# A change to a kernel

A Trainium2 kernel in Tile. Each change is traced through the code before it is run; then its result is given, and at the end why.

## The inputs

From the reference program:

~~~python
kernel_name = 'mk_gnn_preln_d1_gnn_r16_673c24'
~~~

The reference program's inputs, by name, type and shape:

~~~text
x: float32 [1024, 512]
src: int32 [16384]
dst: int32 [16384]
L0_gnn_cond: float32 [16, 256, 512]
L0_gnn_bn_w: float32 [512]
L0_gnn_bn_b: float32 [512]
L0_gnn_gcn_in_w: float32 [512, 512]
L0_gnn_gcn_in_b: float32 [512]
L0_gnn_gcn_out_w: float32 [512, 512]
L0_gnn_gcn_out_b: float32 [512]
L0_gnn_Wq: float32 [4, 512, 512]
L0_gnn_Wk: float32 [4, 512, 512]
L0_gnn_Wv: float32 [4, 512, 512]
L0_gnn_Wo: float32 [4, 512, 512]
L0_gnn_ln2_w: float32 [4, 512]
L0_gnn_ln2_b: float32 [4, 512]
L0_gnn_ln3_w: float32 [4, 512]
L0_gnn_ln3_b: float32 [4, 512]
L0_gnn_geglu_w: float32 [4, 512, 4096]
L0_gnn_geglu_b: float32 [4, 4096]
L0_gnn_ffo_w: float32 [4, 2048, 512]
L0_gnn_ffo_b: float32 [4, 512]
~~~

## The kernel

This version passes the check below. Parts that the changes do not touch are left out, as marked.

~~~python
from contextlib import ExitStack, contextmanager, nullcontext
import concourse.bass as bass
import concourse.tile as tile
from concourse import mybir
from concourse.masks import make_identity
from concourse._compat import with_exitstack
F32 = mybir.dt.float32
F16 = mybir.dt.float16
BF16 = mybir.dt.bfloat16
F32R = mybir.dt.float32r
I32 = mybir.dt.int32
AF = mybir.ActivationFunctionType
OP = mybir.AluOpType
AX = mybir.AxisListType
P = 128
EPS = 1e-5
RSQRT_SEED = float(0x5F3759DF)
TINY = 2.0 ** -12
INWARD = 1.0 - 2.0 ** -13
# ... lines 20 to 46 left out
):
    nc = tc.nc
    pin = tc.keep_in_program_order
    N, D = x.shape
    E = src.shape[0]
    BS, M, DC = cond.shape
    L = Wq.shape[0]
    DFF = ffo_w.shape[1]
    H = 8
    DH = D // H
    NB = N // P
    KC = D // P
    HP = H // 2
    ET = E // P
# ... lines 61 to 69 left out
    rows = ctx.enter_context(tc.tile_pool(name="rows", bufs=1))
    small = ctx.enter_context(tc.tile_pool(name="small", bufs=4))
    dram = ctx.enter_context(tc.tile_pool(name="dram", bufs=1, space=bass.MemoryType.DRAM))
    psum = ctx.enter_context(tc.tile_pool(name="psum", bufs=8, space=bass.MemoryType.PSUM))
    @contextmanager
    def waiting_for(ins, engine):
        traced = nc.cur_bb.bb.instructions
        n = len(traced)
        yield
        for i in traced[n:]:
            if i.engine == engine:
                tc.add_manual_dep(i, ins.ins.name, mybir.DependencyInfo(
                    mybir.DependencyClass.Sync, mybir.DependencyReason.DATA))
    @contextmanager
    def in_order(engine):
        traced = nc.cur_bb.bb.instructions
        n = len(traced)
        before = next((i for i in reversed(traced) if i.engine == engine), None)
        yield
        for i in traced[n:]:
            if i.engine == engine:
                if before is not None:
                    tc.add_manual_dep(i, before.name, mybir.DependencyInfo(
                        mybir.DependencyClass.NoSync, mybir.DependencyReason.DATA))
                before = i
    def bank(name):
        return psum.tile([P, 512], F32, tag="bank", name=name)
    def t512(name, dtype=F32):
        return work.tile([P, 512], dtype, tag="t512", name=name)
    def slot(name):
        return slots.tile([P, 2, 512], F32, tag="slot", name=name)
    def slots_of(n, name):
        return [slot(f"{name}_{i}") for i in range(n)]
# ... lines 103 to 123 left out
        rsqrt.first = nc.vector.tensor_scalar(v, var, float(eps), None, OP.add)
# ... lines 125 to 149 left out
    def scaled(xts, mv, rstd, name, to=None):
        xns = []
        for i, xt in enumerate(xts):
            xn = to[i] if to else t512(f"xn_{name}_{i}")
            scaled.last = nc.vector.tensor_scalar(xn, xt, mv[:, 2 * i:2 * i + 1],
                                                  rstd[:, i:i + 1], OP.subtract, OP.mult)
            xns.append(xn)
# ... lines 157 to 159 left out
    def transposed(t, name, each=lambda ins: ins):
        pt = bank(f"tr_{name}")
        for k in range(4):
            transposed.last = each(nc.tensor.transpose(pt[:, k * P:(k + 1) * P],
# ... lines 164 to 170 left out
    gcols = const.tile([P, L * 2 * DFF // P], F32, name="gcols")
    dinv = const.tile([P, NB], F32, name="dinv")
    x_mean = const.tile([P, 2, NB], F32, name="x_mean")
    x_root, x_shift = (const.tile([P, NB], F32, name=n) for n in ("x_root", "x_shift"))
    c_dram = dram.tile([NB, P, NB, P], F32, name="c_dram")
    dinv_dram = dram.tile([NB, P], F32, name="dinv_dram")
    left_dram = dram.tile([NB, P, N], F32, name="left_dram")
    LN2W, LN2B, LN3W, LN3B = (i * L * KC for i in range(4))
    BNW = 4 * L * KC
    BNB = BNW + KC
    hall = hpool.tile([P, NB, D], F32, name="hall")
    h = [hall[:, nb, :] for nb in range(NB)]
    base_dram = dram.tile([NB, P, D], F32, name="base_dram")
    cond_dram = dram.tile([NG, P, 4 * 512], F32, name="cond_dram")
    f_dram = dram.tile([2, DFF // P, P, 2, 256], F32, name="f_dram")
    def sums_of_b(t, b11, b12, b21, b22, t1, t2, t4, t_last=None):
        t.tensor_tensor(t1, b12, b11, OP.subtract)
        t.tensor_tensor(b12, b22, b12, OP.subtract)
        t.tensor_tensor(t2, b22, t1, OP.subtract)
        return (t_last or t).tensor_tensor(t4, b21, t2, OP.subtract)
    def sums_of_a(t, a11, a12, a21, a22, s1, s2, s4):
        t.tensor_tensor(s1, a21, a22, OP.add)
        t.tensor_tensor(a21, a11, a21, OP.subtract)
        t.tensor_tensor(s2, s1, a11, OP.subtract)
        return t.tensor_tensor(s4, a12, s2, OP.subtract)
    def halves_of(t):
        return t.rearrange("p (a b) -> p a b", a=2)
    def turn_cond(g, by=(0, 1), each=lambda ins: ins):
        t = slots_of(2, f"ct_0_{g}")
        for i, ctile in enumerate(raw_conds.pop(g)):
            pt = four(transposed(ctile, f"cond_{g}_{i}", each))
            for k in range(2):
                to, of = t[k][:, :, i * P:(i + 1) * P], pt[:, 2 * k:2 * k + 2, :]
                if by[k]:
                    nc.vector.tensor_copy(to, of)
                else:
                    nc.scalar.copy(to, of)
# ... lines 208 to 220 left out
    def load_cond(l, g):
        if g < NG:
            raw_x[l, g] = slots_of(2, f"ct_{l}_{g}")
# ... lines 224 to 226 left out
    left = None
    def blocks_of_w(w):
        return [w[k][:, :, d * M:(d + 1) * M] for d in range(2) for k in range(2)]
    def multiply(to, left, right, cols_of, start, each=lambda ins: ins):
        for n, (l0, l1, r0, r1) in enumerate(cols_of):
            at = to if len(cols_of) == 1 else to[:, n * (r1 - r0):(n + 1) * (r1 - r0)]
            for k in range(2):
                each(nc.tensor.matmul(at, left[:, k, l0:l1], right[:, k, r0:r1],
                                      start=start and n == 0 and k == 0,
                                      stop=n == len(cols_of) - 1 and k == 1,
                                      skip_group_check=True))
    def twelve_bits(t):
        return t.bitcast(F32R)
    def left_parts(x, name, t=None):
        parts = [slots_of(len(x), f"{n}_{name}") for n in ("ah", "al", "as")]
# ... lines 242 to 251 left out
    def right_parts(x, name, room=None):
        parts = [slots_of(len(x), f"{n}_{name}") for n in ("bh", "bl", "bs")]
# ... lines 254 to 267 left out
    def split_cond(l, g):
        if g < NG:
            if l == 0:
                save_cond(g)
            conds[g] = left_parts(raw_x.pop((l, g)), f"c_{l}_{g}")
    conds = {}
    def plain(to, left, c, right, of=range(KC)):
# ... lines 275 to 277 left out
    class Twelve:
        def __init__(self, name, left, c, right, to, by):
            self.name, self.left, self.c, self.right = name, left, c, right
            self.to, self.by = to, by
        def multiply(self, which, start, stop):
            left, right = self.left[which], self.right[which]
            for k in range(KC):
                pin(nc.tensor.matmul(self.bank,
                                     twelve_bits(left[k // 2])[:, k % 2,
                                                               self.c * P:(self.c + 1) * P],
                                     twelve_bits(right[k // 2])[:, k % 2, :],
                                     start=start and k == 0, stop=stop and k == KC - 1,
                                     skip_group_check=True))
        def begin(self):
            self.bank = bank(self.name)
            self.multiply(0, True, False)
            self.multiply(1, False, True)
            nc.scalar.mul(self.bank, self.bank, 1.0 + TINY)
        def end(self):
            self.multiply(2, False, True)
            if self.by:
                nc.vector.tensor_copy(self.to(), self.bank)
            else:
                nc.scalar.copy(self.to(), self.bank)
    def staggered(units, beside):
        for i, u in enumerate(units):
            u.begin()
            if i:
                units[i - 1].end()
            if i in beside:
                beside[i]()
        units[-1].end()
    def blocks_in(kept, g, name):
        def block(c):
            def to():
                if g not in kept:
                    kept[g] = slots_of(2, name)
                return kept[g][c // 2][:, c % 2, :]
            return to
        return block
    def keys(l, g, wk, n=0, by=(0, 1)):
        to = blocks_in(kTs, g, f"kT_{l}_{g}")
        return [Twelve(f"k_{l}_{g}_{c}", wk, c, conds[g], to(c), by[c % 2]) for c in range(n, KC)]
    def values(l, g, wv, n=0, by=(0, 1)):
        to = blocks_in(vs, g, f"v_{l}_{g}")
# ... lines 323 to 326 left out
    gp = graph.enter_context(tc.tile_pool(name="graph", bufs=1))
# ... lines 328 to 332 left out
    for nb in range(NB):
# ... lines 334 to 361 left out
    first = gp.tile([P, 2], F32, name="first")
# ... lines 363 to 368 left out
    high = gp.tile([ET, P], F32, name="high")
# ... lines 370 to 401 left out
    (_, load_act, load_pe, load_dve, _), (unsorted,) = nc.values_load_multi_w_load_instructions(total_out, min_val=0,
                                                                   max_val=2 * P)
# ... lines 404 to 411 left out
    for nb, xn in enumerate(scaled(xb, mean, root, "x", xb)):
        with tc.issue_after(cond_turned.ins):
            pt = transposed(xn, f"x{nb}")
        c0 = (nb % 4) * P
# ... lines 416 to 441 left out
    def project_steps(nb, hT, w, name, emit):
        ph = bank(f"hw_{name}_{nb}")
        c0 = (nb % 4) * P
# ... lines 445 to 451 left out
        for _ in project_steps(*args):
# ... lines 453 to 471 left out
        degrees.last = nc.tensor.matmul(pdeg[:, d:d + 1], of_d, ones, start=True, stop=True,
                                        skip_group_check=True)
# ... lines 474 to 516 left out
    def count_any():
        pe = bank("edges_any")
        for i, of in enumerate((edges_f[:, 2, :], high)):
# ... lines 520 to 525 left out
        for quarter in range(4):
            of = [bank(f"ca_{quarter}_{s}") for s in range(4)]
            n0 = quarter * 2 * P
            for t in range(ET):
                low = low_hot(t, f"la_{quarter}_{t}")
                for s in range(NB):
# ... lines 532 to 535 left out
                    c0 = s % 2 * 2 * P
# ... lines 537 to 539 left out
            for q in range(2):
                d = 2 * quarter + q
                c0 = (d % 2 * 2 + q) * P
# ... lines 543 to 592 left out
        for _ in steps:
# ... lines 594 to 606 left out
    with waiting_for(rsqrt.first, mybir.EngineType.PE):
# ... lines 608 to 610 left out
    def aggregate(parts, name, emit):
        for ds in [(0, 1), *((d,) for d in range(2, NB))]:
# ... lines 613 to 619 left out
            for d, to in zip(ds, pa):
                emit(d, to)
    def aggregate_turned(pa, counts, parts, sources, half, stop):
        for k in range(KC):
            for s in sources:
                for i, part in enumerate(parts):
                    nc.tensor.matmul(pa[k], part[s][:, k * P:(k + 1) * P],
                                     counts[s][:, half * 512:(half + 1) * 512],
                                     start=s == 0 and i == 0,
                                     stop=stop and s == sources[-1] and i == 1,
                                     skip_group_check=True)
            yield k
    def add_left_turned(left, rows, pas):
        for d in range(NB):
            nc.sync.dma_start(left.rearrange("p a b -> p (a b)"), left_dram[d])
            c0 = d % 4 * P
            for k in range(KC):
                for part in rows:
                    for s in range(NB):
                        nc.tensor.matmul(pas[d // 4][k][:, c0:c0 + P],
                                         part[s][:, k * P:(k + 1) * P], by_sources(left)[:, s, :],
                                         start=False, stop=False, skip_group_check=True)
    graph.close()
    parts_pool = graph.enter_context(tc.tile_pool(name="parts", bufs=NB))
    high_rows = [parts_pool.tile([P, 512], F32, tag="high", name=f"high_{nb}") for nb in range(NB)]
    parts_in = of_twelve_bits(high_rows), of_twelve_bits(rows_of("hs_low"))
    for nb in range(NB):
        own, hi = hs_in[nb], high_rows[nb]
        if nb == NB - 1:
            nc.scalar.mul(own, own, root[:, nb:nb + 1])
            nc.scalar.copy(parts_in[0][nb], own)
            last_low = nc.gpsimd.tensor_tensor(parts_in[1][nb], own, hi, OP.subtract)
        else:
            nc.scalar.mul(parts_in[0][nb], own, root[:, nb:nb + 1])
            nc.vector.scalar_tensor_tensor(parts_in[1][nb], own, root[:, nb:nb + 1], hi,
                                           OP.mult, OP.subtract)
    nc.gpsimd.tensor_copy(dinv, root)
    def into_h(d, pa):
        nc.vector.scalar_tensor_tensor(h[d], pa, root[:, d:d + 1], h[d], OP.mult, OP.add)
    def acc_tile(name):
        return accs.tile([P, 512], F32, tag="acc", name=name)
    def turn(xn, to_halves, c0, wcol, bcol, name, by=(0, 1), each=lambda ins: ins):
        pt = transposed(xn, name, each)
        for k in range(KC):
            to = to_halves[k // 2][:, k % 2, c0:c0 + P]
            of = pt[:, k * P:(k + 1) * P]
            w, b = cols[:, wcol + k:wcol + k + 1], cols[:, bcol + k:bcol + k + 1]
            if by[k % 2]:
# ... lines 668 to 679 stand in the diff
        banks = [bank(f"sc_{l}_{g}_{u}") for u in range(4)]
        for c2 in range(2):
            for a in range(2):
                for j in range(2):
                    pj = slice(j * DH, (j + 1) * DH)
                    for b in range(2):
                        pin(nc.tensor.matmul(
                            banks[2 * c2 + j][b * NPG:(b + 1) * NPG, a * M:(a + 1) * M],
                            qT[g // 4][c2][pj, a, c0 + b * NPG:c0 + (b + 1) * NPG],
                            kT[c2][pj, a, b * M:(b + 1) * M], start=True, stop=True))
        for u in range(4):
# ... lines 691 to 701 left out
            for a in range(2):
                scores.last = nc.vector.tensor_scalar(pr3[:, a, :], pr3[:, a, :], inv[:, a:a + 1],
# ... lines 704 to 706 left out
    def mix(l, g, probs, v, hooks, each=pin):
        po = bank(f"po_{l}_{g}")
# ... lines 709 to 738 left out
        parts = high, low, third = [t512(f"o{n}_{l}_{g}") for n in "hls"]
        mix.last = nc.scalar.mul(twelve_bits(high), po, INWARD * TINY)
        def rest():
            nc.vector.scalar_tensor_tensor(twelve_bits(low), high, -1.0 / TINY, po, OP.mult, OP.add)
            mix.last = nc.vector.tensor_tensor(twelve_bits(third), high, low, OP.subtract)
            return parts
        return rest
    def attn_out(l, g, left, right, each=lambda ins: ins):
        y, x = bank(f"oy_{l}_{g}"), bank(f"ox_{l}_{g}")
        for which, to in enumerate((y, y, x)):
# ... lines 749 to 758 left out
    def out_parts(l, wo):
        high = four_wide(f"oh_{l}")
# ... lines 761 to 789 left out
    class Quad:
        def __init__(self, l, r, c, left, right, f):
            self.n, self.c, self.f = f"{l}_{r}_{c}", c, f
            self.cv = l * 2 * DFF // P + r * KC + c
            self.left, self.right = left, right
        def product(self, i, to, start, each=lambda ins: ins):
            multiply(to, self.left[i], self.right[i],
                     [(self.c * P, (self.c + 1) * P, 0, 512)], start, each)
        def first(self):
            self.a = bank(f"ga_{self.n}")
            self.product(0, self.a, True)
            if self.c % 2 == 0:
                Quad.room = slot(f"gs1_{self.n}")
            self.s1 = Quad.room[:, self.c % 2, :]
            nc.scalar.copy(self.s1, self.a)
        def second(self):
            self.product(1, self.a, False)
# ... lines 807 to 809 left out
        def rest(self, fill):
            n, bias = self.n, gcols[:, self.cv:self.cv + 1]
            b, c, d = (bank(f"{x}_{n}") for x in ("gb", "gc", "gd"))
            u2, u3 = (acc_tile(f"g{x}_{n}") for x in ("u2", "u3"))
            g0, g1 = (t512(f"{x}_{n}") for x in ("g0", "g1"))
            f0, f1 = self.f.of(self.c)
            def add(to, x, y):
                self.last = pin(nc.vector.tensor_tensor(to, x, y, OP.add))
            self.product(5, b, True, pin)
            add(u2, b, self.s1)
            fill()
            self.product(6, c, True, pin)
            add(u3, c, u2)
            fill()
            self.product(4, d, True, pin)
            add(g1, d, u3)
            self.gate(g1, n)
            fill()
            self.product(3, c, False, pin)
            add(g0, c, u2)
            self.gate(g0, n)
            fill()
            self.product(2, d, False, pin)
            add(d, d, u2)
            pin(nc.vector.scalar_tensor_tensor(f0, self.a, bias, g0, OP.add, OP.mult))
            pin(nc.vector.scalar_tensor_tensor(f1, d, bias, g1, OP.add, OP.mult))
            self.f.store(self.c)
            fill()
            fill()
# ... lines 839 to 867 left out
    class Chunk:
        def __init__(self, l, r, c):
            self.n, self.c = f"{l}_{r}_{c}", c
            self.cv = l * 2 * DFF // P + r * KC + c
            self.x = [flat(slot(f"gxa_{self.n}")), t512(f"gxb_{self.n}")]
            if c % 2 == 0:
                tag = ("row", "last")[c // 2]
                Chunk.room = rows.tile([P, D], F32, tag=tag, name=f"gy_{self.n}")
            self.last = columns_of(Chunk.room)[:, c % 2]
            for k, n in enumerate((2, 1)):
                for j in range(2):
                    c0 = j * DFF + r * D + c * P
                    of = geglu_w[l][2 * k * P:2 * (k + 1) * P, c0:c0 + P]
                    nc.sync.dma_start(columns_of(self.x[k])[:, n * j],
                                      of.rearrange("(k p) f -> p k f", p=P))
            self.parts = [None, None]
# ... lines 884 to 900 left out
        def part(self, i, which):
            n = SPLIT.index(i)
            return self.parts[n // 4][which][:, n % 4]
        def multiply(self, i, which, to, start, stop):
            for k in range(2):
                pin(nc.tensor.matmul(to, self.part(i, which)[:, k, :],
                                     self.rights[i][which].bitcast(F32R)[:, k, :],
                                     start=start and k == 0, stop=stop and k == 1,
                                     skip_group_check=True))
# ... lines 910 to 924 left out
        def gate(self, to, of):
            cg = self.cv + DFF // P
            pin(nc.scalar.activation(to, of, AF.Gelu, bias=gcols[:, cg:cg + 1]))
        def steps(self, sum_next):
            n, bias = self.n, gcols[:, self.cv:self.cv + 1]
            def add(to, x, y):
                pin(nc.vector.tensor_tensor(to, x, y, OP.add))
# ... lines 932 to 936 left out
            s1, u2, u3 = (acc_tile(f"g{x}_{n}") for x in ("s1", "u2", "u3"))
            pin(nc.scalar.copy(s1, self.end(0)))
            self.scale(6)
            yield
            add(u2, self.end(5), s1)
# ... lines 942 to 944 left out
            add(u3, self.end(6), u2)
            self.scale_onto(1, s1)
            g1 = acc_tile(f"g1_{n}")
            d = self.end(4)
            add(g1, d, u3)
            self.scale_onto(3, u3)
# ... lines 951 to 953 left out
            g0 = acc_tile(f"g0_{n}")
            self.gate(g0, self.end(3))
            self.gate(g1, g1)
            for k in range(2):
                pin(nc.tensor.matmul(d, self.last[:, k, :], self.rights[2][:, k, :], start=False,
# ... lines 959 to 961 left out
            add(d, d, u2)
            yield
            pin(nc.vector.scalar_tensor_tensor(f1, d, bias, g1, OP.add, OP.mult))
            self.f.store(self.c)
    class Gated:
        def __init__(self, l, r):
            self.n, self.r, self.tiles = f"{l}_{r}", r, []
        def of(self, c):
            if c == len(self.tiles):
                self.tiles.append(slot(f"fT_{self.n}_{c}"))
            return [self.tiles[c][:, i, :] for i in range(2)]
        def store(self, c):
            for s in range(2):
                nc.sync.dma_start(f_dram[s, self.r * KC + c],
                                  self.tiles[c][:, :, s * M:(s + 1) * M])
    def quads_of(l, r, left, right):
        f = Gated(l, r)
        return f, [Quad(l, r, c, left, right, f) for c in range(KC)]
    UNITS = DFF // (2 * P)
    class Output:
        def __init__(self, l):
            self.l, self.raw, self.f, self.raw_w, self.w, self.banks = l, {}, {}, {}, {}, {}
        def fetch(self, n):
            if n < 2 * UNITS:
                s, u = divmod(n, UNITS)
                self.raw[n] = slot(f"fr_{self.l}_{n}")
                nc.sync.dma_start(self.raw[n], f_dram[s, 2 * u:2 * u + 2].rearrange(
                    "c p i n -> p c (i n)"))
        def split(self, n):
            if n in self.raw:
                self.f[n] = left_parts([self.raw.pop(n)], f"f_{self.l}_{n}", nc.vector)
        def fetch_w(self, u):
            if u < UNITS:
                self.raw_w[u] = slot(f"wff_{self.l}_{u}")
                nc.sync.dma_start(self.raw_w[u], ffo_w[self.l][2 * u * P:2 * (u + 1) * P, :].rearrange(
                    "(k p) f -> p k f", p=P))
        def split_w(self, u):
            x, name = self.raw_w.pop(u), f"wff_{self.l}_{u}"
            h, l, s = self.w[u] = [slot(f"{n}_{name}") for n in ("bh", "bl", "bs")]
            nc.scalar.mul(twelve_bits(h), x, INWARD / TINY)
            yield
            for k in range(2):
                pin(nc.vector.scalar_tensor_tensor(
                    twelve_bits(l)[:, k, :], x[:, k, :], 1.0 / TINY, h[:, k, :], OP.mult,
                    OP.subtract))
                yield
                pin(nc.vector.scalar_tensor_tensor(
                    twelve_bits(s)[:, k, :], h[:, k, :], -TINY, l[:, k, :], OP.mult, OP.add))
# ... lines 1010 to 1013 left out
        def unit(self, n):
            s, u = divmod(n, UNITS)
            left, right = self.f.pop(n), self.w[u]
            for b in range(4):
                if u == 0:
                    self.banks[b] = [bank(f"{x}_{self.l}_{s}_{b}") for x in ("fy", "fx")]
                y, x = self.banks[b]
                for which, to in enumerate((y, y, x)):
                    for k in range(2):
                        pin(nc.tensor.matmul(
                            to, twelve_bits(left[which][0])[:, k, b * P:(b + 1) * P],
                            twelve_bits(right[which])[:, k, :],
                            start=u == 0 and which != 1 and k == 0,
                            stop=u == UNITS - 1 and which != 0 and k == 1, skip_group_check=True))
                if u == UNITS - 1:
# ... lines 1029 to 1084 stand in the diff
    def into_h_and_norm(d, pa):
        into_h(d, pa)
        moments_into(mv_first[d // 4][:, d % 4 * 2:d % 4 * 2 + 2], [h[d]], f"ln2_0_{d}")
        if d == 3:
            scale_first(0, deviations(mv_first[0], "ln2_0_0"))
    def scale_first(half, root):
        blocks = range(4 * half, 4 * half + 4)
        xns.update(zip(blocks, scaled([h[nb] for nb in blocks], mv_first[half], root,
                                      f"ln2_0_{4 * half}")))
        scale_first.last = scaled.last
    def scaled_by_act(blocks, mv, root, name):
        n = len(blocks)
        less = small.tile([P, 4], F32, tag="less", name=f"less_{name}", bufs=2)[:, :n]
        scaled_by_act.last = nc.vector.scalar_tensor_tensor(less, mv.rearrange("p (n c) -> p n c", c=2)[:, :, 0], -1.0,
                                       root, OP.mult, OP.mult)
        def scale(*which):
            for i in which or range(n):
                nb = blocks[i]
# ... lines 1103 to 1106 left out
    mv_ready, to_scale = {}, []
    def take_moments(l, blocks, start=0, stop=None):
        n, name = len(blocks), f"{l}_{blocks[0]}"
        stop = stop or n
        if not start:
            mv_ready[blocks[0]] = small.tile([P, 2 * n], F32, tag=f"mv{n}", name=f"mv_{name}", bufs=2)
        moments_into(mv_ready[blocks[0]][:, 2 * start:2 * stop], [h[nb] for nb in blocks[start:stop]],
                     f"ln2_{name}_{start}")
    def ready_first(l, blocks):
        mv, name = mv_ready.pop(blocks[0]), f"ln2_{l}_{blocks[0]}"
        to_scale.append(scaled_by_act(blocks, mv, deviations(mv, name), name))
    def turn_first(l, blocks, by=((0, 1),)):
        for i, nb in enumerate(blocks):
            xn, c0 = xns.pop(nb), nb % 4 * P
            turn(xn, lnT[nb // 4], c0, LN2W + l * KC, LN2B + l * KC, f"ln2_{l}_{nb}",
                 by[i % len(by)], pin)
    nc.vector.tensor_scalar(cols[:, :2 * L * KC], cols[:, :2 * L * KC], DH ** -0.5, None, OP.mult)
    lnT = [slots_of(2, f"ln2T_0_{i}") for i in range(2)]
    wk = right_parts(raw_wk, "wk_0")
    split_cond(0, 0)
    wv = right_parts(raw_wv, "wv_0")
# ... lines 1128 to 1131 left out
    def four_wide(name):
        return wos.tile([P, 4, 512], F32, tag="wos", name=name)
    def load_counts():
        again = [t.bitcast(F32R).rearrange("p a b -> p (a b)") for t in slots_of(NB, "ce")]
        for to, of in zip(again, c_dram):
            nc.gpsimd.dma_start(to, of.rearrange("p d n -> p (d n)"))
        nc.sync.dma_start(dinv_dram.rearrange("n p -> p n"), dinv)
        row = [t512(f"dinv_{half}") for half in range(2)]
        for half in range(2):
            of = dinv_dram[4 * half:4 * half + 4].rearrange("n p -> (n p)")
            nc.sync.dma_start(row[half], bass.AP(tensor=of.tensor, offset=of.offset,
                                                 ap=[[0, P], [1, 512]]))
        return again, row
    def load_base():
        pairs = slots_of(NB // 2, "base")
# ... lines 1147 to 1150 left out
    def into_parts(nb):
        for rows in hs_out:
            if nb not in rows:
                rows.take(nb)
        high, low = (rows[nb].bitcast(F32R) for rows in hs_out)
        nc.scalar.mul(high, h[nb], dinv[:, nb:nb + 1])
        nc.vector.scalar_tensor_tensor(low, h[nb], dinv[:, nb:nb + 1], hs_out[0][nb], OP.mult,
                                       OP.subtract)
    class RowsInTurn(dict):
        def __init__(self, name):
            self.name = name
        def take(self, nb):
            pair = slot(f"{self.name}_{nb // 2}")
            for i in range(2):
                self[nb // 2 * 2 + i] = pair[:, i, :]
    wq = load_w(Wq[0], "wq_0")
    with tc.issue_after(load_w.last.ins):
        for d in range(NB):
# ... lines 1169 to 1188 stand in the diff
                    take_moments(l, half[1], 0, 2)
# ... lines 1190 to 1225 stand in the diff
        else:
            turn_cond(2)
        ln3T, ln3S, right = [], [], []
        def take_ln3():
            ln3T.extend(slots_of(2, f"ln3T_{l}_{i}") for i in range(2))
            ln3S.extend(slots_of(3, f"ln3S_{l}"))
            right.extend([ln3T[0][0], ln3T[0][1], ln3T[1][1], ln3S[2], ln3S[0], ln3S[1],
                          ln3T[1][0]])
        def ln3_norm(*blocks, behind=None):
            with tc.issue_after(behind.ins) if behind else nullcontext():
                if blocks:
                    of = [h[nb] for nb in blocks]
                    name = f"ln3_{l}_{blocks[0]}"
                    xns.update(zip(blocks, scaled(of, *moments(of, name), name)))
        def ln3_turn(nb, by=(0, 1), each=lambda ins: ins):
            turn(xns.pop(nb), ln3T[nb // 4], nb % 4 * P, LN3W + l * KC, LN3B + l * KC,
                 f"ln3_{l}_{nb}", by, each)
        def ln3_sums(t, nb):
            c0 = nb % 4 * P
            of = [ln3T[i][k][:, :, c0:c0 + P] for k in range(2) for i in range(2)]
            return sums_of_b(t, *of, *(x[:, :, c0:c0 + P] for x in ln3S), nc.gpsimd)
# ... lines 1247 to 1251 left out
        def fetch_x(nb):
            if not fetched:
                fetched["bias"] = rows.tile([P, D], F32, tag="last", name=f"bias_out_{l}")
                load_row(gcn_out_b, 0, "bias_out", fetched["bias"])
            fetched[nb] = acc_tile(f"x_again_{nb}")
            nc.sync.dma_start(fetched[nb], x[nb * P:(nb + 1) * P, :])
        def base_of(nb):
            xt, bias_out, xn = fetched.pop(nb), fetched["bias"], acc_tile(f"again_{nb}")
# ... lines 1260 to 1265 left out
        def add_bias(t, *blocks):
            if not ffb:
                ffb.append(load_row(ffo_b, l * D, f"ffb_{l}"))
            for nb in blocks:
# ... lines 1270 to 1277 left out
        for g in range(NG - 1):
            if g == NG - 2:
                take_ln3()
                raw = load_geglu(l, 0)
# ... lines 1282 to 1284 left out
            if g == NG - 2:
                with waiting_for(scores.last, mybir.EngineType.Pool):
                    left = geglu_weights(l, 0, *raw)
# ... lines 1288 to 1347 left out
        f, quads = quads_of(l, 0, left, right)
        last = l == L - 1
        lnT = None
        Chunk.rights = {2: right[2]}
        def all_parts():
            for i in EARLY:
                x, name = right[i], f"{l}_{i}"
                if i == EARLY[-1]:
                    wide = four_wide(f"gr_{l}")
                    high, mid = wide[:, :2, :], wide[:, 2:, :]
                else:
                    high, mid = slot(f"gr_{name}"), slot(f"gr_{name}")
# ... lines 1360 to 1365 left out
        parts = all_parts()
# ... lines 1367 to 1408 left out
        def split_first():
            long, short = (ready[0].split_steps(low, nc.vector) for low in (False, True))
            next(long)
            next(short)
            return [parts] + [long] * 3 + [short] * 2
# ... lines 1414 to 1426 left out
        before = None
        for r in range(1, R):
            f = Gated(l, r)
            for c in range(KC):
# ... lines 1431 to 1437 left out
                chunk = ready.pop(0)
# ... lines 1439 to 1460 left out
                        load()
                before = flow
        next(ahead)
        output.fetch_w(2)
        output.fetch_w(3)
        for _ in range(3):
            next(before, None)
        def nothing():
            pass
        beside = {}
        if last:
            hs_out.extend(RowsInTurn(f"hs_{n}_out") for n in ("high", "low"))
            def begin_last():
                for nb in (0, 1, 4, 5):
                    into_parts(nb)
            def fetch_counts():
                nonlocal again, dinv_row
                again, dinv_row = load_counts()
            def fetch_last():
                nonlocal w_out
                w_out = out_weights(nc.gpsimd, L, 0, load_w(gcn_out_w, "w_out"))
            beside = {8: begin_last, 9: fetch_counts, 13: fetch_last}
        else:
            half = [0, 1, 4, 5], [2, 3, 6, 7]
            wk, wv = [[], [], []], [[], [], []]
            def fetch_next():
                nonlocal raw_wk
                raw_wk = load_w(Wk[l + 1], f"wk_{l + 1}")
                load_cond(l + 1, 0)
            def fetch_values():
                nonlocal raw_wv
                raw_wv = load_w(Wv[l + 1], f"wv_{l + 1}")
            def split_of(to, raw, name, i):
                for part, t in zip(to, right_parts(raw[i:i + 1], f"{name}_{l + 1}_{i}")):
                    part.extend(t)
            def norm_first():
                take_moments(l + 1, half[0], 2)
                ready_first(l + 1, half[0])
            def fetch_more():
                nonlocal wq
                wq = load_w(Wq[l + 1], f"wq_{l + 1}")
                load_cond(l + 1, 1)
            beside = {8: lambda: (fetch_next(), take_moments(l + 1, half[0], 0, 2)),
# ... lines 1504 to 1506 left out
                      12: lambda: split_cond(l + 1, 0),
                      13: fetch_more,
                      14: lambda: split_of(wv, raw_wv, "wv", 0)}
        with in_order(mybir.EngineType.DVE):
            for n in range(2 * UNITS):
                output.fetch(n + 2)
                output.split(n + 1)
                output.fetch_w(n + 4)
                for _ in range(5):
                    next(ahead, None)
                output.unit(n)
                beside.get(n, nothing)()
            if not last:
                split_of(wv, raw_wv, "wv", 1)
    for nb in (6, 7, 2, 3):
        into_parts(nb)
    parts_out = [{nb: of.bitcast(F32R) for nb, of in rows.items()} for rows in hs_out]
    base = load_base()
    pas = []
    for half in range(2):
        pas.append([bank(f"agg_out_{half}_{k}") for k in range(KC)])
        for _ in aggregate_turned(pas[half], again, parts_out, (0, 1, 4, 5), half, False):
            pass
    aT = [slots_of(2, f"aT_{half}") for half in range(2)]
    with tc.If(unsorted > 0):
        add_left_turned(slot("left_out"), hs_out, pas)
    (a11, a12), (a21, a22) = aT
    s1, s2, s3, s4 = slots_of(4, "as")
    def scale(half, k):
        nc.vector.tensor_tensor(aT[half][k // 2][:, k % 2, :], pas[half][k], dinv_row[half], OP.mult)
    def sum_up(to, x, y, op, i):
        nc.vector.tensor_tensor(to[:, i, :], x[:, i, :], y[:, i, :], op)
    for k in aggregate_turned(pas[0], again, parts_out, (6, 7, 2, 3), 0, True):
        scale(0, k)
    for k in aggregate_turned(pas[1], again, parts_out, (6, 7, 2, 3), 1, True):
        scale(1, k)
        sum_up(*((s3, a11, a21, OP.subtract) if k < 2 else (s1, a21, a22, OP.add)), k % 2)
    for sums in (s2, s1, a11), (s4, a12, s2):
        for i in range(2):
            sum_up(*sums, OP.subtract, i)
    class Rows:
        def __init__(self, p):
            self.p, self.at = p, slice(p * P, (p + 1) * P)
            self.x = bank(f"px_{p}")
            self.base = base[p], base[p + 4]
            self.w = acc_tile(f"pw_{p}")
        def product(self, i, to, start):
            left = (a11, a12, s4, a22, s1, s2, s3)[i]
            multiply(to, left[:, :, self.at], w_out[i], [(0, P, 0, M)], start)
        def add(self, row, at, of, engine=nc.vector):
            at = self.base[row][:, at]
            engine.tensor_tensor(at, of, at, OP.add)
# ... lines 1559 to 1561 left out
        def first(self):
            self.product(0, self.x[:, :M], True)
            nc.scalar.copy(self.w[:, :M], self.x[:, :M])
        def second(self):
            self.product(1, self.x[:, :M], False)
        def shared(self):
            self.y = bank(f"py_{self.p}")
            self.product(5, self.y[:, M:], True)
            u2 = self.w[:, M:]
            nc.vector.tensor_tensor(u2, self.y[:, M:], self.w[:, :M], OP.add)
            for row, j in ((1, 1), (1, 0), (0, 1)):
                self.add(row, slice(j * M, (j + 1) * M), u2, nc.gpsimd)
        def third(self):
            self.product(6, self.y[:, :M], False)
            self.add(1, slice(M, D), self.y[:, :M])
        def fourth(self):
            self.product(4, self.x[:, M:], False)
            self.add(1, slice(M, D), self.x[:, M:])
        def lower(self):
            self.product(3, self.y[:, :M], False)
            self.add(1, slice(0, M), self.y[:, :M])
            self.store(1)
        def upper(self):
            self.product(2, self.x[:, M:], False)
            self.add(0, slice(0, D), self.x)
            self.store(0)
    every = [Rows(p) for p in range(4)]
    for x in every:
        x.first()
# ... lines 1591 to 1627 left out
~~~

## The check

Each version is built for the chip and then run in the instruction-level simulator with its race detector on. The run must end, and the outputs must be finite and agree with the reference within bounds. A version can fail by a data race, a semaphore race, a deadlock, NaN or inf, wrong values, a read of memory that it has not written, or a refusal by the build. The simulator fills memory that was never written with NaN and refuses most reads of bytes that still belong to an earlier tile. Tile gives a tile its slot at its first write; tiles of one tag take their slots in the order in which the code first writes them, while other ready work may be reordered; a deadlock over slots is found when the kernel is built.

## Change 1, to the kernel above

~~~diff
--- before.py
+++ after.py
@@ -668,12 +668,6 @@
                 nc.vector.tensor_scalar(to, of, w, b, OP.mult, OP.add)
             else:
                 nc.scalar.activation(to, of, AF.Identity, bias=b, scale=w)
-    def weight_sums(w, name):
-        s = slots_of(2, name)
-        blk = blocks_of_w(w)
-        s1, s2, s4 = (halves_of(s[i // 2][:, i % 2, :]) for i in range(3))
-        weight_sums.last = sums_of_a(nc.gpsimd, *blk, s1, s2, s4)
-        return [blk[0], blk[1], s4, blk[3], s1, s2, blk[2]]
     def scores(l, g, qT, kT):
         c0 = (g % 4) * P
         probs = {}
@@ -1029,56 +1023,41 @@
                     to = h[4 * (b // 2) + 2 * s + b % 2]
                     nc.vector.scalar_tensor_tensor(to, y, 1.0 + TINY, to, OP.mult, OP.add)
                     nc.vector.tensor_tensor(to, x, to, OP.add)
-    def blocks_of_q(qT, c):
-        return [[qT[n][d][:, c, :] for n in range(2)] for d in range(2)]
-    class QueryQuad:
-        def __init__(self, l, c, left, right, qT):
-            self.n, self.c, self.left, self.right = f"{l}_{c}", c, left, right
-            self.to = blocks_of_q(qT, c)
-        def product(self, i, to, start):
-            multiply(to, self.left[i], self.right[i],
-                     [(self.c * P, (self.c + 1) * P, 0, 512)], start)
-        def first(self):
-            self.a = bank(f"qa_{self.n}")
-            self.product(0, self.a, True)
-            self.s1 = acc_tile(f"qs1_{self.n}")
-            nc.scalar.copy(self.s1, self.a)
-        def second(self):
-            self.product(1, self.a, False)
-            nc.scalar.copy(self.to[0][0], self.a)
-        def rest(self):
-            def add(to, of, term):
-                nc.vector.tensor_tensor(to, of, term, OP.add)
-            b, c, d = (bank(f"{x}_{self.n}") for x in ("qb", "qc", "qd"))
-            u2, u3 = (acc_tile(f"{x}_{self.n}") for x in ("qu2", "qu3"))
-            self.product(5, b, True)
-            add(u2, b, self.s1)
-            self.product(6, c, True)
-            add(u3, c, u2)
-            self.product(4, d, True)
-            add(self.to[1][1], d, u3)
-            self.product(3, c, False)
-            add(self.to[1][0], c, u2)
-            self.product(2, d, False)
-            add(self.to[0][1], d, u2)
-    def queries(l, wq):
-        qT = [slots_of(2, f"qT_{l}_{i}") for i in range(2)]
-        right = [lnT[0][0], lnT[0][1], lnT[1][1], lnS[2], lnS[0], lnS[1], lnT[1][0]]
-        quads = [QueryQuad(l, c, wq, right, qT) for c in range(2)]
-        for q in quads:
-            q.first()
-        for q in quads:
-            q.second()
-        for q in quads:
-            q.rest()
-        return qT
-    def ln_sums(l):
-        wide = four_wide(f"ln2S_{l}")
-        return [wide[:, :2, :], wide[:, 2:, :], slot(f"ln2S_{l}")]
-    def sum_first(t, nb):
-        c0 = nb % 4 * P
-        of = [lnT[i][k][:, :, c0:c0 + P] for k in range(2) for i in range(2)]
-        return sums_of_b(t, *of, *(x[:, :, c0:c0 + P] for x in lnS))
+    class Rows:
+        def __init__(self, l, half, x):
+            self.x, self.n, self.parts = x, f"ln2_{l}_{half}", [[], [], []]
+        def high(self, i):
+            for n, part in zip("hls", self.parts):
+                part.append(slot(f"b{n}_{self.n}_{i}"))
+            nc.scalar.mul(twelve_bits(self.parts[0][i]), self.x[i], INWARD / TINY)
+        def rest(self, i):
+            (h, l, s), x = (t[i] for t in self.parts), self.x[i]
+            for k in range(2):
+                nc.vector.scalar_tensor_tensor(twelve_bits(l)[:, k, :], x[:, k, :], 1.0 / TINY,
+                                               h[:, k, :], OP.mult, OP.subtract)
+            for k in range(2):
+                Rows.last = nc.vector.scalar_tensor_tensor(
+                    twelve_bits(s)[:, k, :], h[:, k, :], -TINY, l[:, k, :], OP.mult, OP.add)
+    class QueryWeights:
+        def __init__(self, l, x):
+            high = four_wide(f"ah_wq_{l}")
+            self.x, self.l = x, l
+            self.parts = [[high[:, :2, :], high[:, 2:, :]], [], []]
+        def high(self, i):
+            for n, part in zip("ls", self.parts[1:]):
+                part.append(slot(f"a{n}_wq_{self.l}_{i}"))
+            nc.scalar.mul(twelve_bits(self.parts[0][i]), self.x[i], INWARD * TINY)
+        def rest(self, i):
+            (h, l, s), x = (t[i] for t in self.parts), self.x[i]
+            nc.vector.scalar_tensor_tensor(twelve_bits(l), h, -1.0 / TINY, x, OP.mult, OP.add)
+            for k in range(2):
+                nc.gpsimd.tensor_tensor(twelve_bits(s)[:, k, :], h[:, k, :], l[:, k, :],
+                                        OP.subtract)
+    def queries(l, half, wq, rows, by):
+        to = blocks_in(qTs, half, f"qT_{l}_{half}")
+        return [Twelve(f"q_{l}_{half}_{c}", wq.parts, c, rows.parts, to(c), by[c % 2])
+                for c in range(KC)]
+    qTs = {}
     xns = {}
     mv_first = [small.tile([P, 2 * 4], F32, tag="mv_first", name=f"mv_first_{i}", bufs=2)
                 for i in range(2)]
@@ -1169,20 +1148,21 @@
             nc.sync.dma_start(c_dram[:, :, d, :].rearrange("s p n -> p s n"), by_sources(C[d]))
     again = dinv_row = w_out = raw_wv = None
     for l in range(L):
-        lnS = []
+        wq = QueryWeights(l, wq)
+        first_rows, more_rows = None, None
         if l:
             units = keys(l, 0, wk, by=(0, 0)) + values(l, 0, wv, by=(0, 0))
             units[0].to()
-            with waiting_for(right_parts.last, mybir.EngineType.Pool):
-                wq = weight_sums(wq, f"wqs_{l}")
         else:
             scale_first(1, deviations(mv_first[1], "ln2_0_4"))
-            with waiting_for(scale_first.last, mybir.EngineType.Pool):
-                wq = weight_sums(wq, "wqs_0")
+            for i in range(2):
+                wq.high(i)
+                with waiting_for(scale_first.last, mybir.EngineType.Pool):
+                    wq.rest(i)
             kTs[0], vs[0], kTs[1] = (begun[n] for n in ("k0", "v0", "k1"))
             units = keys(0, 0, wk, 2) + values(0, 0, wv, 1)
         def turn_some():
-            nonlocal lnT
+            nonlocal lnT, first_rows
             if l:
                 lnT = [slots_of(2, f"ln2T_{l}_{i}") for i in range(2)]
                 with in_order(mybir.EngineType.DVE):
@@ -1190,36 +1170,49 @@
                     turn_first(l, half[0], ((1, 1), (0, 0)))
                     take_moments(l, half[1], 2)
                     ready_first(l, half[1])
-                    lnS.extend(ln_sums(l))
-                    sum_first(nc.vector, 0)
-                    sum_first(nc.vector, 1)
             else:
                 turn_first(0, range(4))
-                lnS.extend(ln_sums(0))
-        def turn_more():
-            to_scale[0](2, 3)
+            first_rows = Rows(l, 0, lnT[0])
+        def split_first(i):
+            first_rows.high(i)
             with in_order(mybir.EngineType.DVE):
-                turn_first(l, half[1][:2], ((1, 1),))
+                first_rows.rest(i)
+        def turn_more(*blocks):
+            with in_order(mybir.EngineType.DVE) if l else nullcontext():
+                turn_first(l, blocks, ((1, 1), (0, 0)))
+        def split_more(i):
+            nonlocal more_rows
+            if not i:
+                more_rows = Rows(l, 1, lnT[1])
+            more_rows.high(i)
+            with in_order(mybir.EngineType.DVE):
+                more_rows.rest(i)
+        def split_wq(i):
+            wq.high(i)
+            with in_order(mybir.EngineType.DVE):
+                wq.rest(i)
+        def staggered_queries(half, rows, beside):
+            staggered(queries(l, half, wq, rows, (1, 0)), beside)
         if l:
             with in_order(mybir.EngineType.Activation):
                 first = to_scale.pop()
-                staggered(units, {1: lambda: first(0, 1), 2: lambda: first(2, 3), 4: turn_some,
-                                  6: lambda: to_scale[0](0, 1), 7: turn_more})
+                staggered(units, {0: lambda: split_wq(0), 1: lambda: first(0, 1),
+                                  2: lambda: first(2, 3), 3: lambda: split_wq(1), 4: turn_some,
+                                  5: lambda: split_first(0), 6: lambda: split_first(1),
+                                  7: lambda: to_scale[0](0, 1)})
+                staggered_queries(0, first_rows, {
+                    0: lambda: (to_scale[0](2, 3), turn_more(*half[1][:2])),
+                    1: lambda: turn_more(*half[1][2:]),
+                    2: lambda: split_more(0), 3: lambda: split_more(1)})
                 to_scale.clear()
-                with in_order(mybir.EngineType.DVE):
-                    turn_first(l, half[1][2:], ((0, 0), (1, 1)))
-                    sum_first(nc.vector, 2)
-                    sum_first(nc.vector, 3)
-                    split_cond(l, 1)
         else:
-            staggered(units, {2: turn_some, len(units) - 1: lambda: turn_first(0, range(4, 8))})
-            sum_first(nc.gpsimd, 0)
-            sum_first(nc.gpsimd, 1)
+            staggered(units, {2: turn_some, 3: lambda: split_first(0), 4: lambda: split_first(1)})
             fetch_cond(2)
-            sum_first(nc.vector, 2)
-            sum_first(nc.vector, 3)
-            split_cond(l, 1)
-        qT = queries(l, wq)
+            staggered_queries(0, first_rows, {0: lambda: turn_more(*range(4, 8)),
+                                              2: lambda: split_more(0), 3: lambda: split_more(1)})
+        split_cond(l, 1)
+        staggered_queries(1, more_rows, {})
+        qT = [qTs.pop(i) for i in range(2)]
         wo = load_w(Wo[l], f"wo_{l}")
         if l:
             load_cond(l, 2)
~~~

### Trace

**Step 1. The hunks.**
- Hunk 1 (668): `weight_sums` is removed. It took two "slot" tiles and did its work on Pool.
- Hunk 2 (1029): `QueryQuad`, the old `queries`, `ln_sums` and `sum_first` are removed. `Rows` (three "slot" tiles per `i`) and `QueryWeights` (one "wos" tile plus two "slot" tiles per `i`) come in, with a `queries` built on `Twelve` and a dict `qTs`.
- Hunk 3 (1169): `wq` becomes a `QueryWeights`. For l = 0 it is split at once; for l > 0 it is split later.
- Hunk 4 (1190): `turn_some` creates `first_rows`. `split_first`, `split_more`, `split_wq` and `staggered_queries` are added, and `turn_more` is rewritten to take `*blocks`. The `staggered` hooks are reordered, and `split_cond(l, 1)` moves between the two query halves.

**Step 2. Are the new split formulas consistent?**
`QueryWeights` holds ah = x·INWARD·T (rounded), al = x − ah/T and as = ah − al. `Rows` holds bh = y·INWARD/T, bl = y/T − bh and bs = bl − T·bh. `Twelve.begin` gives (1+T)(ah·bh + al·bl), and `end` adds as·bs = ah·bl − T·ah·bh − al·bl + T·al·bh. The sum is ah·bh + T·al·bl + ah·bl + T·al·bh, which is (ah/T + al)·T·(bh + bl) = x·y. The arithmetic closes.

**Step 3. Operands and names.**
`twelve_bits(self.parts[0][i])` bitcasts a slice of a [P,4,512] tile to a [P,2,512] view, and the later index `[:, k % 2, c*P:(c+1)*P]` fits it. The Pool subtraction reads and writes SBUF only, so the Trainium skill's PSUM page (GpSimd has no PSUM access) is not offended. `scalar.mul` and the copy into `self.to()` are on engines allowed there.

`class Rows` is defined again after the layer loop, and `def split_first()` again at the tail of each layer body. `Rows(l, 0, lnT[0])` runs inside the loop, before the later class statement. `def split_first(i)` is executed again at the top of each layer, before the lambdas call it. Both names resolve to the new definitions. The parameter `rows` of `queries` shadows the pool only locally.

**Step 4. Layer 0 by hand.**
`wq.high(0)`, `wq.rest(0)` and then i = 1 read the raw `wq` loaded before the loop. Units are k_2, k_3, v_1, v_2, v_3.
- Trip 2 runs `turn_some`: `turn_first(0, range(4))` writes blocks 0 to 3 into `lnT[0]` at c0 = 0, 128, 256, 384, so all 512 columns of both its tiles are written.
- Trips 3 and 4 run `split_first(0)` and `split_first(1)`, reading `lnT[0][0]` and `lnT[0][1]` whole. All bytes have a writer earlier in the code, and Tile derives the waits.
- Queries half 0, trip 0: `turn_more(4, 5, 6, 7)` fills `lnT[1]`. Trips 2 and 3 split it.

Layer 0 closes on `turn_first(0, range(4))` standing before the split.

**Step 5. PSUM banks.**
`Twelve` takes one bank, and `staggered` holds at most two at a time. A turn takes one more. `bufs=8` leaves room at these points. The group's `start` is on the first matmul only, and the later `start=False` follows an ACT scaling of written columns, the form `keys` also has. The PSUM page states that the has_written bits survive ACT writes, so the add goes onto the scaled data.

**Step 6. Layer 1: which blocks are turned when?**
The end of layer 0 sets `half = [0, 1, 4, 5], [2, 3, 6, 7]`, which the change leaves alone. It matches `to = h[4 * (b // 2) + 2 * s + b % 2]`: s = 0 gives 0, 1, 4, 5. There are 8 units (k 0 to 3, v 0 to 3).
- Trip 0: `split_wq(0)` reads the raw weights from `fetch_more`. Closed.
- Trip 1: `first(0, 1)` scales blocks 0 and 1. Trip 2: `first(2, 3)` scales blocks 4 and 5. Trip 3: `split_wq(1)`.
- Trip 4: `turn_some` makes four new `lnT` tiles, then `turn_first(l, half[0], ...)` turns blocks 0, 1, 4, 5 and `ready_first(l, half[1])` prepares the factors for 2, 3, 6, 7.

`turn_first` uses `lnT[nb // 4]` and c0 = nb % 4 · 128. Blocks 0 and 1 go to `lnT[0]`, columns 0 to 255. Blocks 4 and 5 go to `lnT[1]`, columns 0 to 255. Columns 256 to 511 of both are unwritten after trip 4.

**Step 7. Does the split of trip 5 need the missing columns?**
`first_rows = Rows(l, 0, lnT[0])`, and trip 5 calls `split_first(0)`, which issues `nc.scalar.mul(twelve_bits(self.parts[0][i]), self.x[i], INWARD / TINY)`. `self.x[0]` is `lnT[0][0]`, the entire [P,2,512] tile. Columns 256 to 511 belong to blocks 2 and 3.

Their scaling is `to_scale[0](0, 1)` at trip 7, and their turn is `turn_more(*half[1][:2])` at trip 0 of the first queries. Both come later in the code. Under `in_order(Activation)`, the mul of trip 5 is also ahead of the trip 7 scaling on ACT, which feeds those turns. No schedule can let blocks 2 and 3 arrive first.

So the ACT instruction reads half of each partition row that this tile never wrote; the slot holds an earlier tile's bytes or initial NaN. Trip 6 repeats it with `lnT[0][1]`, and the DVE `rest` reads the same columns of x.

**Step 8. Could something else write those columns?**
The removed code avoided this by running queries only after all eight blocks were turned. In the new code the only writes into `lnT` of layer 1 are in `turn_first`. `xns` for 2 and 3 does not exist at trip 5, so they cannot have been turned. Layers beyond the first exist: the `if l:` branches and `Wk[l + 1]` loads serve them.

**Step 9. Remaining places.**
The second half, `Rows(l, 1, lnT[1])`, is split at queries trips 2 and 3, after `turn_more(2, 3)` at trip 0 and `turn_more(6, 7)` at trip 1. By then `lnT[1]` holds 4, 5, 6, 7, so it is complete.

On slots, the first queries of a layer hold about 4 (wq) + 6 + 2 + 6 plus raw tiles. The old form held about 4 + 4 + 1 + 4 + 6 around its queries. The pool's `bufs` is in a left-out line, so no total can be formed. No added in-order edge seen puts a release behind its own waiter.

**Step 10. Weighing.**
The fault of step 7 is certain on every schedule once layer 1 begins: `first_rows` is split while half its columns have no writer. The check refuses such a read before wrong values or NaN reach an output. A slot deadlock at build time would come earlier, but it is only a possibility that the hidden pool size leaves open. The forecast is a refused read of unwritten or foreign bytes at the `scalar.mul` of `split_first(0)` in layer 1.

Verdict before the run: it reads memory that it has not written, or goes out of bounds (chance of passing: 4 in 100).

### Result

The version read memory that it had not written, or went out of bounds.

~~~text
RuntimeError: Attempt to read data for sbuf tensor ln2T_1_0_0_20380 (id: 5813) accessed memory that's potentially conflicting with
  - wv_1_0_20119 (line 100, id: 5773)
~~~

## Trying a fix

Step 7 already found this fault. The message's `ln2T_1_0_0_20380` is its `lnT[0][0]`, read whole in layer 1 before blocks 2 and 3 are turned. The other tile, `wv_1_0_20119`, is the earlier one whose bytes remain in the unwritten columns. Trip 6 repeats the slip with `lnT[0][1]`.

~~~diff
--- before.py
+++ after.py
@@ -1199,8 +1199,9 @@
                 staggered(units, {0: lambda: split_wq(0), 1: lambda: first(0, 1),
                                   2: lambda: first(2, 3), 3: lambda: split_wq(1), 4: turn_some,
-                                  5: lambda: split_first(0), 6: lambda: split_first(1),
-                                  7: lambda: to_scale[0](0, 1)})
+                                  5: lambda: to_scale[0](0, 1),
+                                  6: lambda: turn_more(*half[1][:2]),
+                                  7: lambda: (split_first(0), split_first(1))})
                 staggered_queries(0, first_rows, {
-                    0: lambda: (to_scale[0](2, 3), turn_more(*half[1][:2])),
+                    0: lambda: to_scale[0](2, 3),
                     1: lambda: turn_more(*half[1][2:]),
                     2: lambda: split_more(0), 3: lambda: split_more(1)})
~~~

Trip 5 scales blocks 2 and 3, trip 6 turns them, and trip 7 splits both complete tiles of `lnT[0]` before the first queries. Blocks 6 and 7 are still turned before `split_more`. No tile is added, and the six split slots are asked for later than before, after the last value tile's first write. The main risk is a slot deadlock, since the pool's size is not printed; the new orders on ACT and DVE follow the data. Chance of passing: 77 in 100.

The patched version passed the check.

The run confirms that turning blocks 2 and 3 before the whole-tile splits removes the refused read, and no slot deadlock showed; the patched version was not run on a chip. The patch cures the fault. It gives up the splits beside trips 5 and 6, which now share trip 7, and the turn of 2 and 3 beside the first queries. The forecast's "after the last value tile's first write" rests in part on left-out lines of `values`. Mending the block order in `half` would also need the output's row order to change.

## Why change 1 failed

A tile may be read whole by an instruction such as this `scalar.mul` only when each of its columns has a writer earlier in the code, and layer 1 takes its block order from `half`, not from layer 0. The old kernel kept the same `half`, but `sum_first` 0 and 1 read only the columns of blocks 0, 4 and 1, 5. By the code a chip would be harmed too: stale weights would enter the queries of blocks 2 and 3 (not run).

The trace in hindsight. The forecast was right, by the right cause. Steps 6 and 7 decided it, and both hold. The slot estimate in step 9 rested on the hidden `bufs` and gave no total. Its count for the new form is also too low: beside 4 + 6 + 6 it has only 2, while `lnT[1]` and the first half's `qT` tiles need 2 each. The result settles that doubt for the failing version: the build did not stop on slots, and the run reached layer 1. The patched version passed too, so there was no slot deadlock under its order. Step 7 left open whether the bytes were NaN or an earlier tile's; the message names an earlier tile. The trace named no second fault, and the run of the patched version showed none.

To carry over. When a change replaces per-block reads of a tile by a whole-tile read, list which blocks have been written by that point in every layer, using the actual block order and not the one of layer 0.
